# A change to a kernel

A Trainium2 kernel in raw Bass. Each change is traced through the code before it is run; then its result is given, and at the end why.

## The inputs

From the reference program:

~~~python
kernel_name = 'mk_decoder_postln_d1_seqx_r8_a3f4e9'
~~~

The reference program's inputs, by name, type and shape:

~~~text
x: float32 [4, 256, 256]
ctx_2048: float32 [4, 256, 256]
L0_attn_Wq1: float32 [256, 128]
L0_attn_Wq2: float32 [128, 512]
L0_attn_Wk1: float32 [256, 128]
L0_attn_Wk2: float32 [128, 512]
L0_attn_Wv: float32 [256, 512]
L0_attn_Wo: float32 [512, 256]
L0_attn_norm_w: float32 [512]
L0_ffn_w_gate: float32 [1024, 256]
L0_ffn_w_up: float32 [1024, 256]
L0_ffn_w_down: float32 [256, 1024]
~~~

## The kernel

This version passes the check below. Parts that the changes do not touch are left out, as marked.

~~~python
from contextlib import ExitStack
import concourse.bass as bass
from concourse import mybir
F32 = mybir.dt.float32
F32R = mybir.dt.float32r
ALU = mybir.AluOpType
ACT = mybir.ActivationFunctionType
AX_X = mybir.AxisListType.X
P = 128
B = 4
T = 256
TT = T // P
E = 256
EC = E // P
HD = 128
C = 512
CC = C // P
H = 8
D = T // H
Q = P // D
HP = H // 2
F = 1024
FC = F // P
FP = FC // 2
RMS_EPS = 1e-6
LN_EPS = 1e-5
STACK = 3 * D
# ... lines 28 to 51 stand in the diff
        def sb(name, shape, dt=F32):
            return stack.enter_context(nc.sbuf_tensor(name, shape, dt))
        def sem(name):
            return stack.enter_context(nc.semaphore(name))
        def halves(name, shape):
            return sb(name + "_hi", shape, F32R), sb(name + "_lo", shape, F32R)
        w_low = halves("w_low", [P, 2, EC, HD])
        w_high = halves("w_high", [P, 2, C])
        w_v = halves("w_v", [P, EC, C])
        w_o = halves("w_o", [P, CC, E])
        w_gate = halves("w_gate", [P, EC, F])
        w_up = halves("w_up", [P, EC, F])
        w_down = halves("w_down", [P, FC, E])
        prob = sb("prob", [P, H, EC, E])
        raw = prob[:, :, :, :].rearrange("p (s h) c e -> p s (h c e)", s=4)
        normw = sb("normw", [P, CC])
        res_i = sb("res_i", [P, 2, TT, E])
        res = sb("res", [P, B, TT, E])
        xt_raw = sb("xt_raw", [P, 2, EC, T])
        xt = halves("xt", [P, 2, EC, T])
        low = halves("low", [P, 2, T])
        tan = sb("tan", [P, CC, T])
        dec = sb("dec", [P, CC, T])
# ... lines 75 to 79 left out
        x1_h = halves("x1_h", [P, TT, E])
        ctx_t = sb("ctx_t", [P, B, EC, T])
# ... lines 82 to 98 left out
        rms = sb("rms", [P, TT])
# ... lines 100 to 105 left out
        in_xt = [sem("in_xt0"), sem("in_xt1")]
        in_x = [sem("in_x0"), sem("in_x1")]
        in_ctx, in_ctxt = sem("in_ctx"), sem("in_ctxt")
        in_low, in_high, in_v, in_o, in_norm = (sem(n) for n in ("in_low", "in_high", "in_v", "in_o", "in_norm"))
        in_ffn = [sem(f"in_ffn{c}") for c in range(6)]
        low_w_hi, low_w_lo = sem("low_w_hi"), sem("low_w_lo")
        high_w_hi, high_w_lo = sem("high_w_hi"), sem("high_w_lo")
        v_w_hi, v_w_lo = sem("v_w_hi"), sem("v_w_lo")
        o_scaled, o_w_hi, o_w_lo = sem("o_scaled"), sem("o_w_hi"), sem("o_w_lo")
        ffn_w_hi, ffn_w_lo = sem("ffn_w_hi"), sem("ffn_w_lo")
        xt_hi, xt_lo = sem("xt_hi"), sem("xt_lo")
        consts, const_v = sem("consts"), sem("const_v")
        low_done, low_hi, low_lo = sem("low_done"), sem("low_hi"), sem("low_lo")
        value_done, decay_done, query_done = sem("value_done"), sem("decay_done"), sem("query_done")
        tan1, tan2, dec_done, kv_done = sem("tan1"), sem("tan2"), sem("dec_done"), sem("kv_done")
        state_done, qtan, silu_done, out_done = sem("state_done"), sem("qtan"), sem("silu_done"), sem("out_done")
        sq_done, o_hi, o_lo = sem("sq_done"), sem("o_hi"), sem("o_lo")
        squares_done, sq_turned, ms_done, rms_done = sem("squares_done"), sem("sq_turned"), sem("ms_done"), sem("rms_done")
        mixed_done = sem("mixed_done")
        added = [sem(f"added{n}") for n in range(3)]
        bn_done = [sem(f"bn_done{n}") for n in range(3)]
        mv_done = [sem(f"mv_done{n}") for n in range(3)]
        ve_done = [sem(f"ve_done{n}") for n in range(3)]
        rstd_done = [sem(f"rstd_done{n}") for n in range(3)]
        normed = [sem(f"normed{n}") for n in range(3)]
        ctx_hi, ctx_lo, ctx_stacked = sem("ctx_hi"), sem("ctx_lo"), sem("ctx_stacked")
        x1_hi, x1_lo, x_stacked, x_moved = sem("x1_hi"), sem("x1_lo"), sem("x_stacked"), [sem("x_moved0"), sem("x_moved1")]
        x_out = sem("x_out")
        scores_done, top_done, top_turned = sem("scores_done"), sem("top_done"), sem("top_turned")
        neg_hi, neg_lo, neg_stacked = sem("neg_hi"), sem("neg_lo"), sem("neg_stacked")
        shifted_done, exp_done, sums_done, context_done = sem("shifted_done"), sem("exp_done"), sem("sums_done"), sem("context_done")
        sum_turned, inv_done, inv_spread, weighed = sem("sum_turned"), sem("inv_done"), sem("inv_spread"), sem("weighed")
        x_turned, x2_hi, x2_lo = sem("x_turned"), sem("x2_hi"), sem("x2_lo")
        hidden_done, gtan, gate_done, g_done = sem("hidden_done"), sem("gtan"), sem("gate_done"), sem("g_done")
        g_hi, g_lo, down_done = sem("g_hi"), sem("g_lo"), sem("down_done")
        stored = sem("stored")
        freed_by = {"value": kv_done, "decay": tan1, "query": silu_done, "scores": top_done,
# ... lines 143 to 154 stand in the diff
                    held[n % len(ring)] = step
                    n += 1
# ... lines 157 to 163 stand in the diff
        def _(sp):
            out_v = out.rearrange("b (t p) e -> b p t e", p=P)
            def load_xt(b):
                if b >= 2:
                    sp.wait_ge(xt_lo, b - 1)
                sp.dma_start(xt_raw[:, b % 2, :, :].rearrange("p c t -> p (c t)"), xT[b]).then_inc(in_xt[b % 2], 16)
            def load_x(b):
                if b >= 2:
                    sp.wait_ge(x_out, 16 * (b - 1))
                    sp.wait_ge(x1_lo, b - 1)
                sp.dma_start(res_i[:, b % 2, :, :].rearrange("p t e -> p (t e)"), x[b]).then_inc(in_x[b % 2], 16)
            def load_ctx(b):
                if b >= 1:
                    sp.wait_ge(ctx_lo, b)
                sp.dma_start(ctx_raw[:, :, :].rearrange("p t e -> p (t e)"), ctx[b]).then_inc(in_ctx, 16)
            def stack_rows(dst, parts, b, done):
                for n, src in enumerate(parts):
                    to = dst[n * D:(n + 1) * D, :, :].rearrange("p (j t) e -> p j (t e)", j=Q)
                    sp.dma_start(to.bitcast(F32), src[:, :, :].rearrange("p t e -> p (t e)").bitcast(F32)).then_inc(done, 16)
            def stack_ctx(b):
                sp.wait_ge(ctx_hi, b + 1)
                sp.wait_ge(ctx_lo, b + 1)
                if b >= 1:
                    sp.wait_ge(shifted_done, HP * b)
                stack_rows(c_stack, (ctx_h[0], ctx_h[1], ctx_h[0]), b, ctx_stacked)
            def stack_x(b):
                sp.wait_ge(x1_hi, b + 1)
                sp.wait_ge(x1_lo, b + 1)
                if b >= 1:
                    sp.wait_ge(shifted_done, HP * b)
                stack_rows(x_stack, (x1_h[0], x1_h[0], x1_h[1]), b, x_stacked)
            def move_x(b):
                sp.wait_ge(normed[0], b + 1)
                sp.dma_start(x1_dram[b], res_i[:, b % 2, :, :].rearrange("p t e -> p (t e)")).then_inc(x_out, 16)
                sp.wait_ge(x_out, 16 * (b + 1))
                sp.dma_start(res[:, b, :, :].rearrange("p t e -> p (t e)"),
                             x1_dram[b].rearrange("(d j) e -> j d e", j=Q)).then_inc(x_moved[b % 2], 16)
            def stack_max(b):
                for n, ready in ((0, neg_hi), (1, neg_lo)):
                    sp.wait_ge(ready, b + 1)
                    if b >= 1 and n == 0:
                        sp.wait_ge(shifted_done, HP * b)
                    row = x_stack[STACK + n:STACK + n + 1, :, :].rearrange("p h (c m) -> p (h c) m", c=EC)
                    sp.dma_start(row.bitcast(F32), neg[n][:, :].bitcast(F32)).then_inc(neg_stacked, 16)
            def load_ffn(c):
                slot = c % 4
                if c < 4:
                    sp.wait_ge([low_w_lo, high_w_lo, v_w_lo, o_w_lo][c], 1)
                else:
                    sp.wait_ge(ffn_w_lo, c - 3)
                sp.dma_start(raw[:, slot, :], w_ffn[:, c, :]).then_inc(in_ffn[c], 16)
# ... lines 215 to 256 stand in the diff
            def product(dst, weights, moving, terms, last=None):
                n = 0
                for term in terms:
                    for wn, xn in ((0, 0), (0, 1), (1, 0)):
                        ins = nc.tensor.matmul(dst, weights[wn](term), moving[xn](term),
                                               start=(n == 0), stop=(n == 3 * len(terms) - 1))
                        n += 1
                return ins
            def low_proj(b, i):
                ps = place["low", b, i]
                pe.wait_ge(low_w_hi, 1)
                pe.wait_ge(low_w_lo, 1)
                pe.wait_ge(xt_hi, b + 1)
                pe.wait_ge(xt_lo, b + 1)
                for w in range(2):
                    ins = product(ps[:, w * T:(w + 1) * T], [lambda c, h=h: w_low[h][:, w, c, :] for h in (0, 1)],
                                  [lambda c, h=h: xt[h][:, b % 2, c, :] for h in (0, 1)], range(EC))
                ins.then_inc(low_done, 1)
            def value_proj(b, i):
                ps = place["value", b, i]
                pe.wait_ge(v_w_hi, 1)
                pe.wait_ge(v_w_lo, 1)
                for cc in range(CC):
                    ins = product(ps[:, cc, :], [lambda c, h=h: w_v[h][:, c, cc * P:(cc + 1) * P] for h in (0, 1)],
                                  [lambda c, h=h: xt[h][:, b % 2, c, :] for h in (0, 1)], range(EC))
                ins.then_inc(value_done, 1)
            def high_proj(kind, b, i):
                ps = place[kind, b, i]
# ... lines 285 to 289 left out
                for cc in range(CC):
                    ins = product(ps[:, cc, :], [lambda c, h=h: w_high[h][:, w, cc * P:(cc + 1) * P] for h in (0, 1)],
                                  [lambda c, h=h: low[h][:, w, :] for h in (0, 1)], range(1))
                ins.then_inc(done, 1)
            def squares(b, i):
                ps = place["squares", b, i]
# ... lines 296 to 298 left out
                for cc in range(CC):
                    for j in range(Q):
                        ins = nc.tensor.matmul(ps[j * D:(j + 1) * D, 0:TT * D], ones[:, :], sq[:, cc, :, j, :],
                                               start=(cc == 0), stop=(cc == CC - 1))
                ins.then_inc(squares_done, 1)
            def mixed(b, i):
                ps = place["mixed", b, i]
# ... lines 306 to 327 left out
            def shifted(b, i):
                ps = place["shifted", b, i]
                pe.wait_ge(neg_stacked, 32 * (b + 1))
                for h in range(2):
                    for c in range(EC):
                        ins = nc.tensor.matmul(ps[:, 2 * h + c, :], c_stack[0:ROWS, 2 * i + h, c * P:(c + 1) * P],
                                               x_stack[0:ROWS, 2 * i + h, :], start=True, stop=True)
                ins.then_inc(shifted_done, 1)
            def sums(b, i):
                ps = place["sums", b, i]
                pe.wait_ge(exp_done, HP * (b + 1))
                for n in range(TT * EC):
                    t, c = n // EC, n % EC
                    for j in range(Q):
                        ins = nc.tensor.matmul(ps[j * D:(j + 1) * D, 0:E], pick[:, t, :], prob[:, TT * j + t, c, :],
                                               start=(n == 0), stop=(n == TT * EC - 1))
                ins.then_inc(sums_done, 1)
            def context(b, i):
                ps = place["context", b, i]
                if b == 0:
                    pe.wait_ge(in_ctxt, 16)
                for t in range(TT):
                    for c in range(EC):
                        for j in range(Q):
                            first = t * P + j * D
                            ins = nc.tensor.matmul(ps[j * D:(j + 1) * D, t * E:(t + 1) * E],
# ... lines 354 to 356 left out
            def turn_x(b, i):
                ps = place["turn_x", b, i]
                pe.wait_ge(normed[1], b + 1)
                for c in range(EC):
                    for t in range(TT):
                        ins = nc.tensor.transpose(ps[:, c * T + t * P:c * T + (t + 1) * P],
                                                  res[:, b, t, c * P:(c + 1) * P], ident[:, :])
                ins.then_inc(x_turned, 1)
            def hidden(b, i):
                ps = place["hidden", b, i]
# ... lines 367 to 370 left out
                for n, w in enumerate((w_gate, w_up)):
                    for k in range(2):
                        first = (2 * i + k) * P
                        ins = product(ps[:, 2 * n + k, :], [lambda c, h=h: w[h][:, c, first:first + P] for h in (0, 1)],
                                      [lambda c, h=h: x2t[h][:, c, :] for h in (0, 1)], range(EC))
                ins.then_inc(hidden_done, 1)
            def down(b, i):
                ps = place["down", b, i]
                if b == 0:
# ... lines 380 to 402 stand in the diff
                if b >= 1:
                    act.wait_ge(query_done, b)
                nc.scalar.activation(low[0][:, :, :], ps[:, :].rearrange("p (w t) -> p w t", w=2), ACT.Copy).then_inc(low_hi, 1)
            def decay(b, i):
                ps = place["decay", b, 0]
                act.wait_ge(decay_done, b + 1)
                if b >= 1:
                    act.wait_ge(squares_done, b)
                if b == 0:
                    act.wait_ge(const_v, 1)
# ... lines 413 to 418 stand in the diff
                if b >= 1:
                    act.wait_ge(out_done, b)
                nc.scalar.activation(gat[:, :, :], ps[:, :, :], ACT.Tanh, scale=0.5).then_inc(qtan, 1)
            def outputs(b, i):
                act.wait_ge(out_done, b + 1)
                act.wait_ge(kv_done, b + 1)
                act.wait_ge(dec_done, b + 1)
                nc.scalar.activation(tan[:, :, :], dec[:, :, :], ACT.Square).then_inc(sq_done, 1)
                if b >= 1:
                    act.wait_ge(mixed_done, b)
                nc.scalar.activation(o[0][:, :, :], dec[:, :, :], ACT.Copy).then_inc(o_hi, 1)
            def negate(b, i):
# ... lines 431 to 433 left out
                nc.scalar.activation(neg[0][:, :], place["turn_max", b, 0][0:2 * H, 0:P], ACT.Copy, scale=-1.0).then_inc(neg_hi, 1)
            def exp(b, i):
                act.wait_ge(shifted_done, HP * b + i + 1)
# ... lines 437 to 441 left out
                nc.scalar.activation(prob[:, 2 * i:2 * i + 2, :, :].rearrange("p h c e -> p (h c) e"),
                                     place["shifted", b, i][:, :, :], ACT.Exp, scale=ATT_SCALE).then_inc(exp_done, 1)
            def x2_high(b, i):
                act.wait_ge(x_turned, b + 1)
                if b >= 1:
                    act.wait_ge(hidden_done, FP * b)
                nc.scalar.activation(x2t[0][:, :, :], place["turn_x", b, 0][:, :].rearrange("p (c t) -> p c t", c=EC),
                                     ACT.Copy).then_inc(x2_hi, 1)
            def gate(b, i):
                n = FP * b + i
                act.wait_ge(hidden_done, n + 1)
                if n >= 2:
                    act.wait_ge(g_lo, n - 1)
                    act.wait_ge(g_hi, n - 1)
                nc.scalar.activation(gu[:, n % 2, :].rearrange("p (k t) -> p k t", k=2),
                                     place["hidden", b, i][:, 0:2, :], ACT.Tanh, scale=0.5).then_inc(gtan, 1)
            def g_high(b, i):
# ... lines 459 to 473 stand in the diff
            nc.vector.memset(quarter[:, :], 0.25)
            nc.vector.memset(ones[:, :], 1.0).then_inc(const_v, 1)
            def split_xt(b, i):
                s = b % 2
# ... lines 478 to 493 stand in the diff
                                            w_high[0][:, :, :], ALU.subtract).then_inc(high_w_lo, 1)
# ... lines 495 to 500 stand in the diff
                nc.vector.tensor_tensor(low[1][:, :, :], ps[:, :].rearrange("p (w t) -> p w t", w=2), low[0][:, :, :],
                                        ALU.subtract).then_inc(low_lo, 1)
# ... lines 503 to 514 stand in the diff
                dve.wait_ge(dec_done, b + 1)
                dve.wait_ge(kv_done, b + 1)
                for cc in range(CC):
                    nc.vector.tensor_tensor_scan(hid[:, cc, :], dec[:, cc, :], hid[:, cc, :], 0.0, ALU.mult,
                                                 ALU.subtract).then_inc(state_done, 1)
            def silu(b, i):
                dve.wait_ge(qtan, b + 1)
                nc.vector.scalar_tensor_tensor(out=gat[:, :, :], in0=gat[:, :, :], scalar=1.0, in1=place["query", b, 0][:, :, :],
                                               op0=ALU.add, op1=ALU.mult).then_inc(silu_done, 1)
                dve.wait_ge(silu_done, b + 1)
                dve.wait_ge(state_done, CC * (b + 1))
                for cc in range(CC):
                    ins = nc.vector.tensor_tensor(dec[:, cc, :].rearrange("p (t d j) -> p t j d", t=TT, j=Q),
                                                  gat[:, cc, :].rearrange("p (t j d) -> p t j d", t=TT, j=Q),
                                                  hid[:, cc, :].rearrange("p (t j d) -> p t j d", t=TT, j=Q), ALU.mult)
                ins.then_inc(out_done, 1)
            def turn_squares(b, i):
# ... lines 532 to 535 left out
            def norm_stats(n, b, tile):
                if b >= 1:
                    dve.wait_ge(mv_done[n], TT * b)
                for t in range(TT):
                    nc.vector.bn_stats(bn[:, n, t, :], tile[:, t, :]).then_inc(bn_done[n], 1)
                if b >= 1:
                    dve.wait_ge(normed[n], b)
                for t in range(TT):
                    dve.wait_ge(bn_done[n], TT * b + t + 1)
                    nc.vector.bn_aggr(mv[:, n, t, :], bn[:, n, t, :]).then_inc(mv_done[n], 1)
            def norm_apply(n, b, tile):
                dve.wait_ge(rstd_done[n], b + 1)
                for t in range(TT):
                    ins = nc.vector.tensor_scalar(tile[:, t, :], tile[:, t, :], mv[:, n, t, 0:1], rstd[:, n, t:t + 1],
                                                  ALU.subtract, ALU.mult)
                ins.then_inc(normed[n], 1)
            def add_mixed(b, i):
# ... lines 553 to 555 left out
                x_i = res_i[:, b % 2, :, :]
                for t in range(TT):
                    ins = nc.vector.scalar_tensor_tensor(out=x_i[:, t, :], in0=place["mixed", b, 0][:, t * E:(t + 1) * E],
                                                         scalar=rms[:, t:t + 1], in1=x_i[:, t, :],
                                                         op0=ALU.mult, op1=ALU.add)
                ins.then_inc(added[0], 1)
                dve.wait_ge(added[0], b + 1)
                norm_stats(0, b, x_i)
# ... lines 564 to 575 stand in the diff
                    dve.wait_ge(top_turned, b)
                nc.vector.tensor_reduce(top[:, 2 * i:2 * i + 2, :].rearrange("p h c -> p (h c)"),
                                        place["scores", b, i][:, :, :], AX_X, ALU.max).then_inc(top_done, 1)
            def negate_rest(b, i):
                dve.wait_ge(neg_hi, b + 1)
                if b >= 1:
                    dve.wait_ge(neg_stacked, 32 * b)
                nc.vector.scalar_tensor_tensor(out=neg[1][:, :], in0=place["turn_max", b, 0][0:2 * H, 0:P], scalar=-1.0,
                                               in1=neg[0][:, :], op0=ALU.mult, op1=ALU.subtract).then_inc(neg_lo, 1)
            def spread(b, i):
# ... lines 586 to 588 left out
                nc.vector.transpose(sum_t[:, :, :].rearrange("p a c -> p (a c)"), place["sums", b, 0][:, 0:E]).then_inc(sum_turned, 1)
# ... lines 590 to 594 left out
                if b >= 1:
                    dve.wait_ge(added[1], b)
                for t in range(TT):
                    nc.vector.transpose(inv_b[:, t, :].rearrange("p (a c) -> p a c", c=32),
                                        inv[:, t, :].unsqueeze(2).to_broadcast([P, E // 32, 32])).then_inc(inv_spread, 1)
            def weigh(b, i):
                dve.wait_ge(context_done, b + 1)
                dve.wait_ge(inv_spread, TT * (b + 1))
                nc.vector.tensor_tensor(inv_b[:, :, :], place["context", b, 0][:, :].rearrange("p (t e) -> p t e", t=TT),
                                        inv_b[:, :, :], ALU.mult).then_inc(weighed, 1)
                dve.wait_ge(weighed, b + 1)
                dve.wait_ge(x_moved[b % 2], 16 * (b // 2 + 1))
                nc.vector.tensor_tensor(res[:, b, :, :], res[:, b, :, :], inv_b[:, :, :], ALU.add).then_inc(added[1], 1)
                dve.wait_ge(added[1], b + 1)
                norm_stats(1, b, res[:, b, :, :])
            def norm2(b, i):
                norm_apply(1, b, res[:, b, :, :])
            def x2_rest(b, i):
                dve.wait_ge(x2_hi, b + 1)
                nc.vector.tensor_tensor(x2t[1][:, :, :], place["turn_x", b, 0][:, :].rearrange("p (c t) -> p c t", c=EC),
                                        x2t[0][:, :, :], ALU.subtract).then_inc(x2_lo, 1)
            def gate(b, i):
                n = FP * b + i
                ps = place["hidden", b, i]
                v = gu[:, n % 2, :].rearrange("p (k t) -> p k t", k=2)
                dve.wait_ge(gtan, n + 1)
                nc.vector.scalar_tensor_tensor(out=v, in0=v, scalar=1.0, in1=ps[:, 0:2, :], op0=ALU.add,
                                               op1=ALU.mult).then_inc(gate_done, 1)
# ... lines 623 to 646 stand in the diff
            nc.gpsimd.memset(ident[:, :], 0.0).then_inc(consts, 1)
            nc.gpsimd.memset(power[:, :], -0.5).then_inc(consts, 1)
            pool.wait_ge(consts, 2)
            nc.gpsimd.affine_select(out=ident[:, :], in_=ident[:, :], compare_op=ALU.not_equal, fill=1.0, base=0,
                                    pattern=[[-1, P]], channel_multiplier=1).then_inc(consts, 1)
# ... lines 652 to 658 left out
            def same(out, in_):
                return nc.gpsimd.tensor_scalar(out, in_, 1.0, 0.0, ALU.mult, ALU.add)
            def split_ctx(b):
                pool.wait_ge(in_ctx, 16 * (b + 1))
                if b >= 1:
                    pool.wait_ge(ctx_stacked, stacks * b)
                same(ctx_h[0][:, :, :], ctx_raw[:, :, :]).then_inc(ctx_hi, 1)
                pool.wait_ge(ctx_hi, b + 1)
                nc.gpsimd.tensor_tensor(ctx_h[1][:, :, :], ctx_raw[:, :, :], ctx_h[0][:, :, :], ALU.subtract).then_inc(ctx_lo, 1)
# ... lines 668 to 677 left out
            def split_ffn(c):
                pool.wait_ge(in_ffn[c], 16)
                w = (w_gate, w_gate, w_up, w_up, w_down, w_down)[c]
                k = c % 2
                hi, lo = (x[:, k, :] if c < 4 else x[:, 4 * k:4 * k + 4, :].rearrange("p k n -> p (k n)") for x in w)
                same(hi, raw[:, c % 4, :]).then_inc(ffn_w_hi, 1)
                pool.wait_ge(ffn_w_hi, c + 1)
                nc.gpsimd.tensor_tensor(lo, raw[:, c % 4, :], hi, ALU.subtract).then_inc(ffn_w_lo, 1)
            def outputs(b, i):
                pool.wait_ge(o_hi, b + 1)
                if b >= 1:
                    pool.wait_ge(mixed_done, b)
                nc.gpsimd.tensor_tensor(o[1][:, :, :], dec[:, :, :], o[0][:, :, :], ALU.subtract).then_inc(o_lo, 1)
            def inv_root(out, var, factor, eps, ve_, done_ve, done, b):
                nc.gpsimd.tensor_scalar(ve_, var, factor, eps, ALU.mult, ALU.add).then_inc(done_ve, 1)
                pool.wait_ge(done_ve, b + 1)
                nc.gpsimd.tensor_tensor(out, ve_, power[:, :], ALU.pow).then_inc(done, 1)
            def rms_root(b, i):
                pool.wait_ge(sq_turned, b + 1)
                if b >= 1:
                    pool.wait_ge(added[0], b)
                inv_root(rms[:, :], sq_t[:, :, 0], 1.0 / C, 16 * RMS_EPS, ms[:, :], ms_done, rms_done, b)
            def norm_root(n, b):
                pool.wait_ge(mv_done[n], TT * (b + 1))
                if b >= 1:
                    pool.wait_ge(normed[n], b)
                inv_root(rstd[:, n, :], mv[:, n, :, 1], 1.0, LN_EPS, ve[:, n, :], ve_done[n], rstd_done[n], b)
            def g_rest(b, i):
                n = FP * b + i
# ... lines 707 to 725 stand in the diff
    import concourse.bacc as bacc
    import numpy as np
    from concourse.bass_utils import run_bass_kernel_spmd
    def rows(w):
        return w.reshape(-1, P, w.shape[-1]).transpose(1, 0, 2).reshape(P, -1)
    def channels(z):
        return z.transpose(0, 2, 1).reshape(B, EC, P, T).transpose(0, 2, 1, 3).reshape(B, P, EC * T)
    def interleaved(z):
        return z.reshape(B, TT, Q, D, E).transpose(0, 3, 2, 1, 4).reshape(B, P, TT * E)
    x, c = np.asarray(x), np.asarray(ctx_2048)
    wq1, wk1, wq2, wk2, wv, wo, norm_w, gate, up, down = (np.asarray(w) for w in (
        L0_attn_Wq1, L0_attn_Wk1, L0_attn_Wq2, L0_attn_Wk2, L0_attn_Wv, L0_attn_Wo, L0_attn_norm_w,
        L0_ffn_w_gate, L0_ffn_w_up, L0_ffn_w_down))
    arrays = {
        "xT": channels(x),
        "x": interleaved(x),
        "ctx": interleaved(c),
        "ctxT": channels(c).transpose(1, 0, 2).reshape(P, B * EC * T),
# ... lines 744 to 754 left out
    x1_dram = nc.dram_tensor("x1_dram", (B, P, TT * E), F32, kind="Internal").ap()
# ... lines 756 to 758 left out
~~~

## The check

Each version is built for the chip and then run in the instruction-level simulator with its race detector on. The run must end, and the outputs must be finite and agree with the reference within bounds. A version can fail by a data race, a semaphore race, a deadlock, NaN or inf, wrong values, a read of memory that it has not written, or a refusal by the build. The simulator fills memory that was never written with NaN and refuses most reads of bytes that still belong to an earlier tile.

## Change 1, to the kernel above

~~~diff
--- before.py
+++ after.py
@@ -28,24 +28,75 @@
 ROWS = STACK + 2
 ATT_SCALE = float(D) ** -0.5
 PLAN = {
-    "mix": [0.0, 11.0, 22.0, 34.0],
-    "att": [18.0, 31.0, 44.0, 60.0],
-    "ffn": [46.0, 62.0, 80.0, 100.0],
+    "pe.low": ([0.0, 11.0, 22.0, 34.0], 1, 0.0),
+    "pe.decay": ([1.6, 12.6, 23.6, 35.6], 1, 0.0),
+    "pe.value": ([3.2, 14.2, 25.2, 37.2], 1, 0.0),
+    "pe.query": ([5.9, 16.9, 27.9, 39.9], 1, 0.0),
+    "pe.squares": ([14.0, 25.0, 36.0, 48.0], 1, 0.0),
+    "pe.mixed": ([15.0, 26.0, 37.0, 49.0], 1, 0.0),
+    "pe.scores": ([23.0, 36.0, 49.0, 65.0], 4, 1.0),
+    "pe.turn_max": ([28.0, 41.0, 54.0, 70.0], 1, 0.0),
+    "pe.shifted": ([32.0, 45.0, 58.0, 74.0], 4, 1.0),
+    "pe.sums": ([37.0, 50.0, 63.0, 79.0], 1, 0.0),
+    "pe.context": ([38.0, 51.0, 64.0, 80.0], 1, 0.0),
+    "pe.turn_x": ([43.0, 56.0, 69.0, 85.0], 1, 0.0),
+    "pe.hidden": ([46.0, 62.0, 80.0, 100.0], 4, 3.0),
+    "pe.down": ([59.0, 75.0, 93.0, 113.0], 2, 2.6),
+    "act.xt": ([-0.2, 10.8, 21.8, 33.8], 1, 0.0),
+    "act.low": ([1.4, 12.4, 23.4, 35.4], 1, 0.0),
+    "act.decay": ([3.0, 14.0, 25.0, 37.0], 1, 0.0),
+    "act.query": ([6.8, 17.8, 28.8, 40.8], 1, 0.0),
+    "act.outputs": ([11.0, 22.0, 33.0, 45.0], 1, 0.0),
+    "act.x1": ([20.0, 31.0, 42.0, 54.0], 1, 0.0),
+    "act.negate": ([29.0, 42.0, 55.0, 71.0], 1, 0.0),
+    "act.exp": ([33.0, 46.0, 59.0, 75.0], 4, 1.0),
+    "act.x2": ([44.0, 57.0, 70.0, 86.0], 1, 0.0),
+    "act.gate": ([49.0, 65.0, 83.0, 103.0], 4, 3.0),
+    "act.g": ([51.0, 67.0, 85.0, 105.0], 4, 3.0),
+    "dve.xt": ([0.0, 11.0, 22.0, 34.0], 1, 0.0),
+    "dve.low": ([1.7, 12.7, 23.7, 35.7], 1, 0.0),
+    "dve.recur": ([6.0, 17.0, 28.0, 40.0], 1, 0.0),
+    "dve.silu": ([7.0, 18.0, 29.0, 41.0], 1, 0.0),
+    "dve.squares": ([14.5, 25.5, 36.5, 48.5], 1, 0.0),
+    "dve.mixed": ([17.5, 28.5, 39.5, 51.5], 1, 0.0),
+    "dve.norm1": ([19.0, 30.0, 41.0, 53.0], 1, 0.0),
+    "dve.x1": ([20.1, 31.1, 42.1, 54.1], 1, 0.0),
+    "dve.max": ([24.0, 37.0, 50.0, 66.0], 4, 1.0),
+    "dve.negate": ([29.1, 42.1, 55.1, 71.1], 1, 0.0),
+    "dve.spread": ([38.0, 51.0, 64.0, 80.0], 1, 0.0),
+    "dve.weigh": ([40.0, 53.0, 66.0, 82.0], 1, 0.0),
+    "dve.norm2": ([42.0, 55.0, 68.0, 84.0], 1, 0.0),
+    "dve.x2": ([44.1, 57.1, 70.1, 86.1], 1, 0.0),
+    "dve.gate": ([49.5, 65.5, 83.5, 103.5], 4, 3.0),
+    "dve.down": ([65.0, 81.0, 99.0, 119.0], 2, 0.5),
+    "dve.norm3": ([66.5, 82.5, 100.5, 120.5], 1, 0.0),
+    "pool.outputs": ([9.0, 20.0, 31.0, 43.0], 1, 0.0),
+    "pool.rms": ([14.8, 25.8, 36.8, 48.8], 1, 0.0),
+    "pool.norm1": ([18.0, 29.0, 40.0, 52.0], 1, 0.0),
+    "pool.ctx": ([3.0, 30.0, 44.0, 60.0], 1, 0.0),
+    "pool.norm2": ([41.0, 54.0, 67.0, 83.0], 1, 0.0),
+    "pool.g": ([51.5, 67.5, 85.5, 105.5], 4, 3.0),
+    "pool.norm3": ([66.0, 82.0, 100.0, 120.0], 1, 0.0),
+    "pool.weights": ([10.0], 6, 3.0),
+    "sp.xt": ([-1, 1.0, 20.0, 30.0], 1, 0.0),
+    "sp.ctx": ([2.0, 25.0, 42.0, 58.0], 1, 0.0),
+    "sp.x": ([1.5, 10.0, 30.0, 42.0], 1, 0.0),
+    "sp.weights": ([6.0], 6, 2.0),
+    "sp.ctx_t": ([12.0], 1, 0.0),
+    "sp.stack_ctx": ([8.0, 44.0, 60.0, 75.0], 1, 0.0),
+    "sp.stack_x": ([20.0, 45.0, 61.0, 76.0], 1, 0.0),
+    "sp.move_x": ([21.0, 46.0, 62.0, 77.0], 1, 0.0),
+    "sp.stack_max": ([31.0, 52.0, 68.0, 83.0], 1, 0.0),
+    "sp.store": ([70.0, 90.0, 101.0, 120.0], 1, 0.0),
 }
-def in_order(steps):
+def in_order(engine):
     out = []
-    for phase, at, name, parts, each in steps:
-        for b in range(B):
-            for i in range(parts):
-                out.append((PLAN[phase][b] + at + i * each, len(out), name, b, i))
+    for name, (starts, parts, each) in PLAN.items():
+        if name.split(".")[0] == engine:
+            for b, start in enumerate(starts):
+                for i in range(parts):
+                    out.append((start + i * each, len(out), name.split(".")[1], b, i))
     return [(name, b, i) for _, _, name, b, i in sorted(out)]
-PE_STEPS = [
-    ("mix", 0.0, "low", 1, 0), ("mix", 3.2, "value", 1, 0), ("mix", 1.6, "decay", 1, 0),
-    ("mix", 5.9, "query", 1, 0), ("mix", 14.0, "squares", 1, 0), ("mix", 15.0, "mixed", 1, 0),
-    ("att", 5.0, "scores", HP, 1.0), ("att", 10.0, "turn_max", 1, 0), ("att", 14.0, "shifted", HP, 1.0),
-    ("att", 19.0, "sums", 1, 0), ("att", 20.0, "context", 1, 0), ("att", 25.0, "turn_x", 1, 0),
-    ("ffn", 0.0, "hidden", FP, 3.0), ("ffn", 13.0, "down", 1, 0),
-]
 PAIR_KINDS = ("value", "decay", "query", "scores", "shifted", "hidden")
 def decoder_layer(nc, xT, x, ctx, ctxT, w1, w2, wv, wo, norm, w_ffn, out, x1_dram):
     with ExitStack() as stack:
@@ -143,12 +194,11 @@
                     "shifted": exp_done, "hidden": g_done, "low": low_lo, "squares": sq_turned,
                     "mixed": added[0], "turn_max": neg_lo, "sums": sum_turned, "context": weighed,
                     "turn_x": x2_lo, "down": added[2]}
-        parts_of = {s[2]: s[3] for s in PE_STEPS}
         place, before = {}, {}
         for ring, kinds in ((pair, True), (single, False)):
             held = [None] * len(ring)
             n = 0
-            for step in in_order(PE_STEPS):
+            for step in in_order("pe"):
                 if (step[0] in PAIR_KINDS) == kinds:
                     place[step] = ring[n % len(ring)]
                     before[step] = held[n % len(ring)]
@@ -157,7 +207,7 @@
         def wait_freed(pe, step):
             if before[step] is not None:
                 kind, b, i = before[step]
-                pe.wait_ge(freed_by[kind], parts_of[kind] * b + i + 1)
+                pe.wait_ge(freed_by[kind], PLAN["pe." + kind][1] * b + i + 1)
         stacks = 16 * 3
         block = stack.enter_context(nc.Block())
         @block.sync
@@ -215,42 +265,21 @@
             def store(b):
                 sp.wait_ge(normed[2], b + 1)
                 sp.dma_start(out_v[b], res[:, b, :, :]).then_inc(stored, 16)
+            def load_ctx_t(b):
+                sp.dma_start(ctx_t[:, :, :, :].rearrange("p b c t -> p (b c t)"), ctxT).then_inc(in_ctxt, 16)
             sp.dma_start(raw[:, 0, 0:2 * EC * HD], w1).then_inc(in_low, 16)
             load_xt(0)
             sp.dma_start(raw[:, 1, :], w2).then_inc(in_high, 16)
             sp.dma_start(raw[:, 2, :], wv).then_inc(in_v, 16)
-            load_xt(1)
             sp.dma_start(normw[:, :], norm).then_inc(in_norm, 16)
             sp.dma_start(raw[:, 3, :], wo).then_inc(in_o, 16)
-            load_x(0)
-            load_ctx(0)
-            stack_ctx(0)
-            load_ffn(0)
-            load_xt(2)
-            load_ffn(1)
-            load_ffn(2)
-            load_x(1)
-            load_ffn(3)
-            sp.dma_start(ctx_t[:, :, :, :].rearrange("p b c t -> p (b c t)"), ctxT).then_inc(in_ctxt, 16)
-            load_ffn(4)
-            load_ffn(5)
-            stack_x(0)
-            load_ctx(1)
-            load_xt(3)
-            move_x(0)
-            load_x(2)
-            stack_max(0)
-            for b in range(1, B):
-                stack_ctx(b)
-                stack_x(b)
-                if b + 1 < B:
-                    load_ctx(b + 1)
-                move_x(b)
-                if b + 2 < B:
-                    load_x(b + 2)
-                stack_max(b)
-            for b in range(B):
-                store(b)
+            do = {"xt": load_xt, "x": load_x, "ctx": load_ctx, "ctx_t": load_ctx_t, "stack_ctx": stack_ctx,
+                  "stack_x": stack_x, "move_x": move_x, "stack_max": stack_max, "store": store}
+            for kind, b, i in in_order("sp"):
+                if kind == "weights":
+                    load_ffn(i)
+                elif (kind, b) != ("xt", 0):
+                    do[kind](b)
             sp.wait_ge(stored, 16 * B)
         @block.tensor
         def _(pe):
@@ -380,23 +409,34 @@
                     pe.wait_ge(ffn_w_lo, 6)
                 pe.wait_ge(g_hi, FP * (b + 1))
                 pe.wait_ge(g_lo, FP * (b + 1))
-                for t in range(TT):
-                    ins = product(ps[:, t * E:(t + 1) * E], [lambda c, h=h: g[h][:, c, t * P:(t + 1) * P] for h in (0, 1)],
-                                  [lambda c, h=h: w_down[h][:, c, :] for h in (0, 1)], range(FC))
-                ins.then_inc(down_done, 1)
+                product(ps[:, 0:E], [lambda c, h=h: g[h][:, c, i * P:(i + 1) * P] for h in (0, 1)],
+                        [lambda c, h=h: w_down[h][:, c, :] for h in (0, 1)], range(FC)).then_inc(down_done, 1)
             do = {"low": low_proj, "value": value_proj, "squares": squares, "mixed": mixed, "scores": scores,
                   "turn_max": turn_max, "shifted": shifted, "sums": sums, "context": context,
                   "turn_x": turn_x, "hidden": hidden, "down": down,
                   "decay": lambda b, i: high_proj("decay", b, i), "query": lambda b, i: high_proj("query", b, i)}
-            for kind, b, i in in_order(PE_STEPS):
+            for kind, b, i in in_order("pe"):
                 wait_freed(pe, (kind, b, i))
                 do[kind](b, i)
         @block.scalar
         def _(act):
-            act.wait_ge(in_high, 16)
-            nc.scalar.activation(w_high[0][:, :, :], raw[:, 1, :].rearrange("p (w n) -> p w n", w=2), ACT.Copy).then_inc(high_w_hi, 1)
-            act.wait_ge(in_v, 16)
-            nc.scalar.activation(w_v[0][:, :, :], raw[:, 2, :].rearrange("p (c n) -> p c n", c=EC), ACT.Copy).then_inc(v_w_hi, 1)
+            def xt_high(b, i):
+                s = b % 2
+                act.wait_ge(in_xt[s], 16 * (b // 2 + 1))
+                if b >= 2:
+                    act.wait_ge(value_done, b - 1)
+                    act.wait_ge(low_done, b - 1)
+                nc.scalar.activation(xt[0][:, s, :, :], xt_raw[:, s, :, :], ACT.Copy).then_inc(xt_hi, 1)
+                if b == 0:
+                    act.wait_ge(in_high, 16)
+                    nc.scalar.activation(w_high[0][:, :, :], raw[:, 1, :].rearrange("p (w n) -> p w n", w=2), ACT.Copy).then_inc(high_w_hi, 1)
+                    act.wait_ge(in_v, 16)
+                    nc.scalar.activation(w_v[0][:, :, :], raw[:, 2, :].rearrange("p (c n) -> p c n", c=EC), ACT.Copy).then_inc(v_w_hi, 1)
+            def x1_high(b, i):
+                act.wait_ge(normed[0], b + 1)
+                if b >= 1:
+                    act.wait_ge(x_stacked, stacks * b)
+                nc.scalar.activation(x1_h[0][:, :, :], res_i[:, b % 2, :, :], ACT.Copy).then_inc(x1_hi, 1)
             def low_high(b, i):
                 ps = place["low", b, 0]
                 act.wait_ge(low_done, b + 1)
@@ -413,6 +453,12 @@
                 nc.scalar.activation(tan[:, :, :], ps[:, :, :], ACT.Tanh, scale=0.5).then_inc(tan1, 1)
                 act.wait_ge(tan1, b + 1)
                 nc.scalar.activation(tan[:, :, :], tan[:, :, :], ACT.Tanh, bias=quarter[:, 0:1], scale=0.25).then_inc(tan2, 1)
+                act.wait_ge(tan2, b + 1)
+                if b >= 1:
+                    act.wait_ge(o_lo, b)
+                    act.wait_ge(o_hi, b)
+                    act.wait_ge(sq_done, b)
+                nc.scalar.activation(dec[:, :, :], tan[:, :, :], ACT.Copy, bias=0.5, scale=0.5).then_inc(dec_done, 1)
             def query(b, i):
                 ps = place["query", b, 0]
                 act.wait_ge(query_done, b + 1)
@@ -459,15 +505,12 @@
                 n = FP * b + i
                 act.wait_ge(g_done, n + 1)
                 if b >= 1:
-                    act.wait_ge(down_done, b)
+                    act.wait_ge(down_done, TT * b)
                 nc.scalar.activation(g[0][:, 2 * i:2 * i + 2, :], gu[:, n % 2, :].rearrange("p (k t) -> p k t", k=2),
                                      ACT.Copy).then_inc(g_hi, 1)
-            steps = [("mix", 1.4, "low", 1, 0), ("mix", 3.0, "decay", 1, 0), ("mix", 6.8, "query", 1, 0),
-                     ("mix", 11.0, "outputs", 1, 0), ("att", 11.0, "negate", 1, 0), ("att", 15.0, "exp", HP, 1.0),
-                     ("att", 26.0, "x2", 1, 0), ("ffn", 3.0, "gate", FP, 3.0), ("ffn", 5.0, "g", FP, 3.0)]
-            do = {"low": low_high, "decay": decay, "query": query, "outputs": outputs, "negate": negate,
+            do = {"xt": xt_high, "x1": x1_high, "low": low_high, "decay": decay, "query": query, "outputs": outputs, "negate": negate,
                   "exp": exp, "x2": x2_high, "gate": gate, "g": g_high}
-            for kind, b, i in in_order(steps):
+            for kind, b, i in in_order("act"):
                 do[kind](b, i)
         @block.vector
         def _(dve):
@@ -478,16 +521,8 @@
                 dve.wait_ge(in_xt[s], 16 * (b // 2 + 1))
                 if b >= 2:
                     dve.wait_ge(value_done, b - 1)
-                nc.vector.tensor_copy(xt[0][:, s, :, :], xt_raw[:, s, :, :]).then_inc(xt_hi, 1)
                 dve.wait_ge(xt_hi, b + 1)
                 nc.vector.tensor_tensor(xt[1][:, s, :, :], xt_raw[:, s, :, :], xt[0][:, s, :, :], ALU.subtract).then_inc(xt_lo, 1)
-            raw_low = raw[:, 0, 0:2 * EC * HD].rearrange("p (w n) -> p w n", w=2)
-            low_view = [w[:, :, :, :].rearrange("p w c n -> p w (c n)") for w in w_low]
-            dve.wait_ge(in_low, 16)
-            nc.vector.tensor_copy(low_view[0], raw_low).then_inc(low_w_hi, 1)
-            dve.wait_ge(low_w_hi, 1)
-            nc.vector.tensor_tensor(low_view[1], raw_low, low_view[0], ALU.subtract).then_inc(low_w_lo, 1)
-            def split_early(b, i):
                 if b == 0:
                     dve.wait_ge(high_w_hi, 1)
                     nc.vector.tensor_tensor(w_high[1][:, :, :], raw[:, 1, :].rearrange("p (w n) -> p w n", w=2),
@@ -495,6 +530,12 @@
                     dve.wait_ge(v_w_hi, 1)
                     nc.vector.tensor_tensor(w_v[1][:, :, :], raw[:, 2, :].rearrange("p (c n) -> p c n", c=EC),
                                             w_v[0][:, :, :], ALU.subtract).then_inc(v_w_lo, 1)
+            raw_low = raw[:, 0, 0:2 * EC * HD].rearrange("p (w n) -> p w n", w=2)
+            low_view = [w[:, :, :, :].rearrange("p w c n -> p w (c n)") for w in w_low]
+            dve.wait_ge(in_low, 16)
+            nc.vector.tensor_copy(low_view[0], raw_low).then_inc(low_w_hi, 1)
+            dve.wait_ge(low_w_hi, 1)
+            nc.vector.tensor_tensor(low_view[1], raw_low, low_view[0], ALU.subtract).then_inc(low_w_lo, 1)
             def low_rest(b, i):
                 ps = place["low", b, 0]
                 dve.wait_ge(low_hi, b + 1)
@@ -503,12 +544,7 @@
             def recur(b, i):
                 dve.wait_ge(tan2, b + 1)
                 if b >= 1:
-                    dve.wait_ge(state_done, CC * b)
                     dve.wait_ge(out_done, b)
-                    dve.wait_ge(o_lo, b)
-                    dve.wait_ge(o_hi, b)
-                    dve.wait_ge(sq_done, b)
-                nc.vector.tensor_scalar(dec[:, :, :], tan[:, :, :], 0.5, 0.5, ALU.mult, ALU.add).then_inc(dec_done, 1)
                 dve.wait_ge(value_done, b + 1)
                 nc.vector.scalar_tensor_tensor(out=hid[:, :, :], in0=tan[:, :, :], scalar=1.0, in1=place["value", b, 0][:, :, :],
                                                op0=ALU.subtract, op1=ALU.mult).then_inc(kv_done, 1)
@@ -564,12 +600,9 @@
             def norm1(b, i):
                 x_i = res_i[:, b % 2, :, :]
                 norm_apply(0, b, x_i)
-                dve.wait_ge(normed[0], b + 1)
-                if b >= 1:
-                    dve.wait_ge(x_stacked, stacks * b)
-                nc.vector.tensor_copy(x1_h[0][:, :, :], x_i).then_inc(x1_hi, 1)
+            def x1_rest(b, i):
                 dve.wait_ge(x1_hi, b + 1)
-                nc.vector.tensor_tensor(x1_h[1][:, :, :], x_i, x1_h[0][:, :, :], ALU.subtract).then_inc(x1_lo, 1)
+                nc.vector.tensor_tensor(x1_h[1][:, :, :], res_i[:, b % 2, :, :], x1_h[0][:, :, :], ALU.subtract).then_inc(x1_lo, 1)
             def maximum(b, i):
                 dve.wait_ge(scores_done, HP * b + i + 1)
                 if b >= 1:
@@ -623,24 +656,19 @@
                 dve.wait_ge(gate_done, n + 1)
                 nc.vector.tensor_tensor(v, v, ps[:, 2:4, :], ALU.mult).then_inc(g_done, 1)
             def add_down(b, i):
-                dve.wait_ge(down_done, b + 1)
+                dve.wait_ge(down_done, TT * b + i + 1)
                 dve.wait_ge(normed[1], b + 1)
-                nc.vector.scalar_tensor_tensor(out=res[:, b, :, :], in0=place["down", b, 0][:, :].rearrange("p (t e) -> p t e", t=TT),
-                                               scalar=0.5, in1=res[:, b, :, :], op0=ALU.mult, op1=ALU.add).then_inc(added[2], 1)
-                dve.wait_ge(added[2], b + 1)
-                norm_stats(2, b, res[:, b, :, :])
+                nc.vector.scalar_tensor_tensor(out=res[:, b, i, :], in0=place["down", b, i][:, 0:E], scalar=0.5,
+                                               in1=res[:, b, i, :], op0=ALU.mult, op1=ALU.add).then_inc(added[2], 1)
+                if i == TT - 1:
+                    dve.wait_ge(added[2], TT * (b + 1))
+                    norm_stats(2, b, res[:, b, :, :])
             def norm3(b, i):
                 norm_apply(2, b, res[:, b, :, :])
-            steps = [("mix", 0.0, "xt", 1, 0), ("mix", 0.5, "early", 1, 0), ("mix", 1.7, "low", 1, 0), ("mix", 6.0, "recur", 1, 0),
-                     ("mix", 7.0, "silu", 1, 0), ("mix", 14.5, "turn_squares", 1, 0), ("mix", 17.5, "add_mixed", 1, 0),
-                     ("mix", 19.0, "norm1", 1, 0), ("att", 6.0, "max", HP, 1.0), ("att", 11.1, "negate", 1, 0),
-                     ("att", 20.0, "spread", 1, 0), ("att", 22.0, "weigh", 1, 0), ("att", 24.0, "norm2", 1, 0),
-                     ("att", 26.1, "x2", 1, 0), ("ffn", 3.5, "gate", FP, 3.0), ("ffn", 19.0, "add_down", 1, 0),
-                     ("ffn", 20.5, "norm3", 1, 0)]
-            do = {"xt": split_xt, "early": split_early, "low": low_rest, "recur": recur, "silu": silu, "turn_squares": turn_squares,
-                  "add_mixed": add_mixed, "norm1": norm1, "max": maximum, "negate": negate_rest, "spread": spread,
-                  "weigh": weigh, "norm2": norm2, "x2": x2_rest, "gate": gate, "add_down": add_down, "norm3": norm3}
-            for kind, b, i in in_order(steps):
+            do = {"xt": split_xt, "low": low_rest, "recur": recur, "silu": silu, "squares": turn_squares,
+                  "mixed": add_mixed, "x1": x1_rest, "norm1": norm1, "max": maximum, "negate": negate_rest, "spread": spread,
+                  "weigh": weigh, "norm2": norm2, "x2": x2_rest, "gate": gate, "down": add_down, "norm3": norm3}
+            for kind, b, i in in_order("dve"):
                 do[kind](b, i)
         @block.gpsimd
         def _(pool):
@@ -707,19 +735,11 @@
                 pool.wait_ge(g_hi, n + 1)
                 nc.gpsimd.tensor_tensor(g[1][:, 2 * i:2 * i + 2, :], gu[:, n % 2, :].rearrange("p (k t) -> p k t", k=2),
                                         g[0][:, 2 * i:2 * i + 2, :], ALU.subtract).then_inc(g_lo, 1)
-            def weights(b, i):
-                if b == 0:
-                    for c in range(2 * i, 2 * i + 2):
-                        split_ffn(c)
             split_wo()
-            split_ctx(0)
-            steps = [("mix", 9.0, "outputs", 1, 0), ("mix", 10.0, "weights", 3, 6), ("mix", 14.8, "rms", 1, 0), ("mix", 18.0, "norm1", 1, 0),
-                     ("att", 4.0, "ctx", 1, 0), ("att", 23.0, "norm2", 1, 0), ("ffn", 5.5, "g", FP, 3.0),
-                     ("ffn", 20.0, "norm3", 1, 0)]
             do = {"outputs": outputs, "rms": rms_root, "norm1": lambda b, i: norm_root(0, b),
                   "norm2": lambda b, i: norm_root(1, b), "norm3": lambda b, i: norm_root(2, b), "g": g_rest,
-                  "weights": weights, "ctx": lambda b, i: split_ctx(b + 1) if b + 1 < B else None}
-            for kind, b, i in in_order(steps):
+                  "weights": lambda b, i: split_ffn(i), "ctx": lambda b, i: split_ctx(b)}
+            for kind, b, i in in_order("pool"):
                 do[kind](b, i)
 def kernel(x, ctx_2048, L0_attn_Wq1, L0_attn_Wq2, L0_attn_Wk1, L0_attn_Wk2, L0_attn_Wv, L0_attn_Wo,
            L0_attn_norm_w, L0_ffn_w_gate, L0_ffn_w_up, L0_ffn_w_down):
~~~

### Trace

1. The diff, hunk by hunk.
   - `PLAN` and `in_order(engine)` replace `PE_STEPS` and the per-engine `steps` lists. This changes every queue, SP included.
   - Ring placement and `wait_freed` take part counts from `PLAN`; `down` now has 2 parts.
   - SP: the hand-written DMA order is replaced by `in_order("sp")`, touching `xt_raw`, `res_i`, `ctx_raw`, the stacks, `x1_dram`, `raw`, and `x_out`, `x1_lo`, `ctx_lo`, `in_ffn`.
   - PE: `down` produces one `[P, E]` block per part and increments `down_done` per part.
   - ACT: new `xt_high` (with the early weight halves), new `x1_high`, and the `dec` write at the end of `decay`; `g` waits for `TT * b`.
   - DVE: loses the `xt[0]`, `x1_h[0]` and `dec` writes; `early` merges into `xt`; `x1_rest` is new; `add_down` works per tile.
   - Pool: `split_ffn` runs once per step, and `ctx` takes all four batches from the plan.

2. `dec` on ACT. The write is `activation(dec, tan, ACT.Copy, bias=0.5, scale=0.5)`, which gives 0.5·tan+0.5, the same as the removed `tensor_scalar`. The Trainium skill's ScalarE page gives func(scale·in+bias) with immediates allowed.
   - Does it overwrite `dec` before batch b-1 has been read? It waits for `o_lo`, `o_hi` and `sq_done` at b. ACT `outputs(b-1)` waited for `out_done`, which follows `state_done`, so the scans and the product are ordered as well.
   - `tan` is next written by `outputs`, after `kv_done` and `dec_done` at b+1. The following `decay` waits for `squares_done`. Closed.

3. `recur` drops `wait_ge(state_done, CC * b)`. `hid` is rewritten after `out_done >= b`, and `silu(b-1)` waited for `state_done >= CC*b` before the products that raise `out_done`. The scans still wait for `dec_done >= b+1`. Closed.

4. `xt` halves. ACT writes `xt[0]` after `in_xt`, `value_done >= b-1` and `low_done >= b-1`. DVE writes `xt[1]` after `xt_hi >= b+1`, so it inherits both. `load_xt(b)` overwrites `xt_raw` after `xt_lo >= b-1`. That increment belongs to batch b-2 and comes after ACT's read through `xt_hi`. Closed by `dve.wait_ge(xt_hi, b + 1)`.

5. `x1_h` halves. ACT waits for `normed[0] >= b+1` and `x_stacked >= 48*b`. SP stacks only after `x1_hi` and `x1_lo` at b, so DVE's read of `x1_h[0]` for b-1 is ordered too. `x1_rest` waits for `x1_hi`, which follows `normed[0]`. Closed.

6. `down` in two parts. `down_done` reaches 2 per batch. `add_down` waits for 2b+i+1, `g_high` for 2b, and `wait_freed` for `added[2] >= 2b+i+1`.
   - `added[2]` rises once per part, and the statistics wait for 2(b+1).
   - Part i uses columns 0:E of its own place and the same K chunks. For b=0, i=1 the values are 2 and 2; for b=3, i=1 they are 8 and 8. Closed.

7. SP order, from sorting the `sp.` entries, with `xt` 0 skipped because it was issued already: xt1 1.0, x0 1.5, ctx0 2.0, ffn0 6, ffn1 8, stack_ctx0 8, ffn2 10, x1 10, ffn3 12, ctx_t 12, ffn4 14, ffn5 16, xt2 20, stack_x0 20, move_x0 21, ctx1 25, xt3 30, x2 30, stack_max0 31, ctx2 42, x3 42, stack_ctx1 44, stack_x1 45, move_x1 46, stack_max1 52, and so on. Equal times at 8, 10 and 12 follow dictionary order, which may swap those pairs and changes nothing below. This is one instruction stream, so a wait on SP holds every later SP entry.

8. The first tie needs care: `sp.ctx` precedes `sp.x` in `PLAN`, and `sp.x` precedes `sp.weights`, so x1 comes before ffn2. `load_x(1)` has no wait, so this is harmless.

9. Can SP stall at the weights? ffn4 waits for `ffn_w_lo >= 1`, which Pool gives in `split_ffn(0)` at 10, after `outputs(0)` at 9. `outputs(0)` needs only batch 0's projections, whose inputs are already issued. ffn5 waits for 2, given by Pool at 13. Both close on that order.

10. Can SP stall between 20 and 31? xt2 waits for `xt_lo >= 1`. stack_x0 waits for `x1_hi` and `x1_lo` at 1. That chain needs `in_x[0]` (x0 issued at 1.5), Pool's rms at 14.8 and Pool's norm1 at 18, and the weight splits between them have their DMAs issued.
    - move_x0 increments `x_out` to 16 and waits for 16.
    - x2 executes `sp.wait_ge(x_out, 16 * (b - 1))` with b=2, that is 16, already met, and `x1_lo >= 1`, met.

11. Is the wait of x3 met? `load_x(3)` executes `sp.wait_ge(x_out, 16 * (b - 1))` = `wait_ge(x_out, 32)`.
    - The increments of `x_out` come from `sp.dma_start(x1_dram[b], ...).then_inc(x_out, 16)` in `move_x(b)`. `move_x`'s own wait `16 * (b + 1)` shows that the count is one 16 per batch.
    - After move_x0 the value is 16. The next one is `move_x(1)`, with start 46.0 in `"sp.move_x": ([21.0, 46.0, 62.0, 77.0], ...)`. x3 has start 42.0 in `"sp.x": ([1.5, 10.0, 30.0, 42.0], ...)`.
    - SP therefore waits at x3 for 32 while the only instruction that would raise `x_out` from 16 to 32 stands behind it on SP. The old loop called `move_x(b)` before `load_x(b + 2)`, so it had no such cycle.

12. Could another queue give the missing 16? No other printed line increments `x_out`. An extra increment elsewhere would already break the exact per-batch counts in `move_x`. The suspicion stands.

13. Consequence: stack_ctx1, stack_x1, move_x1 and stack_max1 are never issued. PE `shifted(1)` waits for `neg_stacked >= 64` with 32 present, and DVE `weigh(1)` waits for `x_moved[1]`. All the stores (70 and later) lie behind x3 too, so `stored` never reaches 64.

14. Remaining places. ctx2 at 42 waits for `ctx_lo >= 2`. Pool `ctx(1)` at 30 needs `ctx_stacked >= 48`, which came from stack_ctx0, so it closes and SP does reach x3. The weight halves on ACT and DVE at b=0 keep their waits: `in_high`, `in_v`, `high_w_hi`, `v_w_hi`. The `raw` slots are still released by the `_lo` semaphores. The single PSUM ring's length is in lines left out, so its reuse order is not judged beyond `wait_freed`.

15. Weighing. The moved halves, the `dec` write and the split `down` are ordered by the printed waits, and no race or wrong value was found there. The SP self-wait at `load_x(3)` does not depend on timing: it holds on every schedule, because producer and waiter are on the same queue in the wrong order. The forecast is a hang, with `x_out` at 16 and SP waiting for 32.

Verdict before the run: it deadlocks (chance of passing: 2 in 100).

### Result

The version deadlocked.

~~~text
DeadlockException: Deadlock detected!
simulate(): machine quiescent with 5 timeline(s) still parked — deadlock:
  Core 0: SP waits for an instruction of its own.
  Core 0: SP is stuck at I-105 (EventSemaphore, just before kernel.py:224): x_out (Sem180) is 16 and must be >= 32. SP I-120 (DMACopy, kernel.py:247) would add 16, but comes 10 instructions after this wait, on the same engine; 2 more instructions would add to it.
  Core 0: PE is stuck at I-619 (EventSemaphore, just before kernel.py:349): ctx_stacked (Sem174) is 48 and must be >= 96. SP I-110 (DMACopy, kernel.py:232) would add 16, but comes 3 instructions after I-105, where SP is stuck; 8 more instructions would add to it.
  Core 0: PL is stuck at I-2600 (EventSemaphore, just before kernel.py:720): mv_done0 (Sem160) is 4 and must be >= 6. DVE I-2184 (BNStatsAggregate, kernel.py:581) would add 1, but comes 17 instructions after I-2158, where DVE is stuck; 3 more instructions would add to it.
  Core 0: DVE is stuck at I-2158 (EventSemaphore, just before kernel.py:610): scores_done (Sem181) is 4 and must be >= 5. PE I-623 (Matmult, kernel.py:349) would add 1, but comes 4 instructions after I-619, where PE is stuck; 11 more instructions would add to it.
  Core 0: ACT is stuck at I-1830 (EventSemaphore, just before kernel.py:467): query_done (Sem137) is 3 and must be >= 4. PE I-753 (Matmult, kernel.py:290) would add 1, but comes 118 instructions after I-619, where PE is stuck.
~~~

## Trying a fix

Step 11 found it: SP's I-105 is `load_x(3)`, wanting `x_out` at 32 from I-120 in `move_x(1)` behind it. `sp.x` moves to 47. The same order slip sits in `store(0)` before `stack_ctx(3)`, and in DVE `down` behind `spread(2)` and `spread(3)`.

~~~diff
--- before.py
+++ after.py
@@ -69,5 +69,5 @@
     "dve.x2": ([44.1, 57.1, 70.1, 86.1], 1, 0.0),
     "dve.gate": ([49.5, 65.5, 83.5, 103.5], 4, 3.0),
-    "dve.down": ([65.0, 81.0, 99.0, 119.0], 2, 0.5),
+    "dve.down": ([63.0, 79.0, 99.0, 119.0], 2, 0.5),
     "dve.norm3": ([66.5, 82.5, 100.5, 120.5], 1, 0.0),
     "pool.outputs": ([9.0, 20.0, 31.0, 43.0], 1, 0.0),
@@ -81,5 +81,5 @@
     "sp.xt": ([-1, 1.0, 20.0, 30.0], 1, 0.0),
     "sp.ctx": ([2.0, 25.0, 42.0, 58.0], 1, 0.0),
-    "sp.x": ([1.5, 10.0, 30.0, 42.0], 1, 0.0),
+    "sp.x": ([1.5, 10.0, 30.0, 47.0], 1, 0.0),
     "sp.weights": ([6.0], 6, 2.0),
     "sp.ctx_t": ([12.0], 1, 0.0),
@@ -88,5 +88,5 @@
     "sp.move_x": ([21.0, 46.0, 62.0, 77.0], 1, 0.0),
     "sp.stack_max": ([31.0, 52.0, 68.0, 83.0], 1, 0.0),
-    "sp.store": ([70.0, 90.0, 101.0, 120.0], 1, 0.0),
+    "sp.store": ([84.0, 90.0, 101.0, 120.0], 1, 0.0),
 }
 def in_order(engine):
~~~

`move_x(1)` now precedes `load_x(3)`. `store(0)` follows all stacking, so `norm3(0)` may stand behind `max`. Two `down` parts likely fill a two-slot single ring, making `sums(2)` need `added[2]` at 1 and `sums(3)` need 3; DVE now gives both before `spread`. Only queue positions move; every wait and count stays. The risk is the unseen ring length and waits in left-out lines, so passing is likely. Chance of passing: 86 in 100.

The patched version passed the check.

The run confirms the three lines together; no line was tested alone, and the patched version was not run on a chip. The `down` line rests on the length of the single ring and on the wait of `spread`, both in left-out lines, though the first paragraph of the try states the slip as a fact. `store(0)` at 84 stands later than its cycle asks: it need follow only `stack_ctx(3)` at 75 and, if the left-out `scores` waits for `x_stacked` too, `stack_x(3)` at 76.

## Why change 1 failed

The deciding rule comes from the code and the message: a wait cannot be met by a later instruction of its own in-order stream. Before the change, the hand-written loop protected these lines: it called `move_x(b)` before `load_x(b + 2)`, and all the stores came after it. The wait of `load_x(3)` is unchanged in the patch, so the order is mended and no check is silenced. A chip would hang as well (not run).

The trace in hindsight. The forecast of the trace was right, and step 11 decided it. Step 12's doubt about another source is settled: the message counts only I-120 and two more, which fits `move_x` of batches 1 to 3.

Step 7 lists ffn2 before x1 at 10 but leaves ties open; the sort puts x1 first, as step 8 says, which changes nothing. Step 8 calls this the first tie, but the one at 8 comes earlier. Step 13 names waits that the code has, but not the places where the engines stop: "PE `shifted(1)` waits for `neg_stacked >= 64`" and "DVE `weigh(1)` waits for `x_moved[1]`". Both stop earlier: PE in `scores` of batch 1, and DVE in the `max` that waits for it. The PE wait stands in left-out lines, but `stack_ctx(1)` at 44 was printed.

Step 13 puts the stores behind x3, but the trace does not look for a cycle of their own. `store(0)` at 70 waits for `norm3(0)`, which DVE runs at 66.5, after the first `max` of batch 3 at 66. That `max` needs scores which, if batch 3 waits as batch 1 does, need `stack_ctx(3)` at 75, behind the store. No run showed this cycle alone.

Step 6 closes `down` on its counts and does not weigh the extra ring place against `spread`. Step 14 left the PSUM ring's length open; the runs do not settle it, though the patched version passes with `down` moved ahead of `spread`.

To carry over. When the hand-written order of a queue is replaced by a sort over planned start times, take each wait on that queue and check that every increment it needs from the same queue, here `move_x(b - 2)` for `load_x(b)`, sorts before it for every batch. Then follow the waits that pass through other queues and come back, as `store(0)` does through `norm3(0)`.
